# A change to a kernel

A Trainium2 kernel in raw Bass for eight cores. Each change is traced through the code before it is run; then its result is given, and at the end why.

## The inputs

From the reference program:

~~~python
kernel_name = 'mk_seq_postln_d1_jaxref_2048_823dc1'
def setup_inputs(seed: int = 0):
    np.random.seed(seed)
    _w = jnp.asarray
    def _L0_attn_setup():
        import jax, jax.numpy as jnp
        import numpy as np
        import math
        B, T, DIM, NH = (2, 2048, 2048, 16)
        HD = DIM // NH
        def rotate_half(x):
            h = x.shape[-1] // 2
            return jnp.concatenate([-x[..., h:], x[..., :h]], axis=-1)
        def rope_tables(t_len, rot_dim, base=10000.0, dtype=jnp.float32):
            inv_freq = 1.0 / base ** (jnp.arange(0, rot_dim, 2, dtype=dtype) / rot_dim)
            t = jnp.arange(t_len, dtype=dtype)
            ang = jnp.einsum('i,j->ij', t, inv_freq)
            return (jnp.sin(ang), jnp.cos(ang))
        def apply_rope(q, k, sin, cos):
            h = q.shape[-1] // 2
            q1, q2 = (q[..., :h], q[..., h:])
            k1, k2 = (k[..., :h], k[..., h:])
            sin = sin[None, None]
            cos = cos[None, None]
            q1r = q1 * cos + rotate_half(q1) * sin
            k1r = k1 * cos + rotate_half(k1) * sin
            return (jnp.concatenate([q1r, q2], axis=-1), jnp.concatenate([k1r, k2], axis=-1))
        key = jax.random.key(seed)
        ks = jax.random.split(key, 5)
        s = 1.0 / math.sqrt(DIM)
        return {'x': jax.random.normal(ks[0], (B, T, DIM), jnp.float32), 'wq': jax.random.normal(ks[1], (DIM, DIM), jnp.float32) * s, 'wk': jax.random.normal(ks[2], (DIM, DIM), jnp.float32) * s, 'wv': jax.random.normal(ks[3], (DIM, DIM), jnp.float32) * s, 'wo': jax.random.normal(ks[4], (DIM, DIM), jnp.float32) * s}
    _L0_attn_in = _L0_attn_setup()
    def _L0_ffn_setup():
        import jax, jax.numpy as jnp
        import numpy as np
        DIM = 2048
        HID = 5632
        ZERO_POINT = 128.0
        def _qlinear(x, wq, scale):
            W = (wq.astype(jnp.float32) - ZERO_POINT) * scale[:, None]
            return jnp.einsum('bsd,hd->bsh', x, W)
        key = jax.random.key(seed)
        ks = jax.random.split(key, 7)
        B, S = (4, 2048)
        sg = jax.random.uniform(ks[1], (HID,)) * (0.02 / np.sqrt(DIM)) + 0.0001
        su = jax.random.uniform(ks[3], (HID,)) * (0.02 / np.sqrt(DIM)) + 0.0001
        sd = jax.random.uniform(ks[5], (DIM,)) * (0.02 / np.sqrt(HID)) + 0.0001
        return {'x': jax.random.normal(ks[0], (B, S, DIM), dtype=jnp.float32), 'wq_gate': jax.random.randint(ks[2], (HID, DIM), 0, 256, dtype=jnp.int32), 's_gate': sg, 'wq_up': jax.random.randint(ks[4], (HID, DIM), 0, 256, dtype=jnp.int32), 's_up': su, 'wq_down': jax.random.randint(ks[6], (DIM, HID), 0, 256, dtype=jnp.int32), 's_down': sd}
    _L0_ffn_in = _L0_ffn_setup()
    _d = {
        "L0_attn_x": _L0_attn_in["x"],
        "L0_attn_wq": _L0_attn_in["wq"],
        "L0_attn_wk": _L0_attn_in["wk"],
        "L0_attn_wv": _L0_attn_in["wv"],
        "L0_attn_wo": _L0_attn_in["wo"],
        "L0_ffn_wq_gate": _L0_ffn_in["wq_gate"],
        "L0_ffn_s_gate": _L0_ffn_in["s_gate"],
        "L0_ffn_wq_up": _L0_ffn_in["wq_up"],
        "L0_ffn_s_up": _L0_ffn_in["s_up"],
        "L0_ffn_wq_down": _L0_ffn_in["wq_down"],
        "L0_ffn_s_down": _L0_ffn_in["s_down"],
    }
    _x0 = _d["L0_attn_x"]
    _d["L0_attn_x"] = jax.random.normal(jax.random.fold_in(jax.random.key(seed), 1), (8, 2048, 2048), dtype=_x0.dtype)
    del _x0
    return _d
~~~

## The kernel

This version passes the check below. Parts that the changes do not touch are left out, as marked.

~~~python
import math
import numpy as np
import ml_dtypes
import concourse.bass as bass
import concourse.mybir as mybir
from concourse.bass_utils import run_bass_kernel_spmd
F32 = mybir.dt.float32
BF16 = mybir.dt.bfloat16
I32 = mybir.dt.int32
AF = mybir.ActivationFunctionType
AL = mybir.AluOpType
bfdt = ml_dtypes.bfloat16
T = 2048
D = 2048
# ... lines 15 to 17 left out
NT = 16
NDI = 16
NHT = 44
# ... lines 21 to 26 stand in the diff
ARENA_F32_COLS = 53120
KB = 1024
OFF_XT = 0
OFF_WO = 64 * KB
OFF_QT = 96 * KB
# ... lines 32 to 41 left out
OFF_ACCB = 184 * KB
OFF_LROW = 186 * KB
OFF_RB = 190 * KB
OFF_YST = 194 * KB
NW = 5
# ... lines 47 to 64 stand in the diff
OFF_SU = OFF_C + 432
OFF_LQ = OFF_C + 624
# ... lines 67 to 77 left out
def build_program():
    nc = bass.Bass("TRN2", target_bir_lowering=False)
    x_h = nc.dram_tensor("x", [T, D], F32, kind="ExternalInput").ap()
    xT_h = nc.dram_tensor("xT", [D, T], F32, kind="ExternalInput").ap()
    wq_h = nc.dram_tensor("wq_c", [NH, 128, D], F32, kind="ExternalInput").ap()
# ... lines 83 to 90 stand in the diff
    sd_h = nc.dram_tensor("sd_b", [128, 2048], F32, kind="ExternalInput").ap()
    out_h = nc.dram_tensor("out", [T, D], F32, kind="ExternalOutput").ap()
    y_sp = nc.dram_tensor("y_sp", [NH, 128, T], BF16, kind="Internal").ap()
    rl_sp = nc.dram_tensor("rl_sp", [NM, 512], F32, kind="Internal").ap()
    x1f = nc.dram_tensor("x1f", [T, D], F32, kind="Internal").ap()
    x1b = nc.dram_tensor("x1b", [T, D], BF16, kind="Internal").ap()
    r_sp = nc.dram_tensor("r_sp", [T // 2, D], F32, kind="Internal").ap()
# ... lines 98 to 105 left out
    AB = nc.alloc_sbuf_tensor("AB", [128, ARENA_F32_COLS], F32)
    PS = nc.alloc_psum_tensor("PS", [128, 4096], F32)
    ps_ap = PS.ap()
    def f32(off_b, p, cols):
        return AB.ap()[0:p, off_b // 4: off_b // 4 + cols]
    def bf16(off_b, p, cols):
        return AB.ap()[0:p, off_b // 4: off_b // 4 + cols // 2].bitcast(BF16)
    def bank(b, n=1):
        return ps_ap[:, b * 512:(b + n) * 512]
    XT = bf16(OFF_XT, 128, NDI * 2048)
    QT = [bf16(OFF_QT + i * 4096, 128, 2048) for i in range(2)]
    KT = [bf16(OFF_KT + i * 4096, 128, 2048) for i in range(2)]
    V = [bf16(OFF_V + i * 4096, 128, 2048) for i in range(2)]
    VTS = bf16(OFF_VTS, 128, 2048)
    W = [bf16(OFF_W + i * 4096, 128, 2048) for i in range(NW)]
# ... lines 121 to 130 left out
    RB = [f32(OFF_RB + i * 2048, 128, 512) for i in range(2)]
    YST = [bf16(OFF_YST + i * 1024, 128, 512) for i in range(3)]
# ... lines 133 to 157 stand in the diff
    MV2 = [f32(OFF_MV2 + i * 64, 128, 16) for i in range(2)]
# ... lines 159 to 164 stand in the diff
    xt_ld = [sem(f"xt_ld{i}") for i in range(NDI)]
    w_ld = [sem(f"w_ld{i}") for i in range(NW)]
    wo_ld = [sem(f"wo_ld{i}") for i in range(NH)]
    pe_pro = sem("pe_pro"); pe_job = sem("pe_job"); pe_s = sem("pe_s"); pe_pv = sem("pe_pv"); pe_l = sem("pe_l")
    act_pro = sem("act_pro"); act_job = sem("act_job"); act_exp = sem("act_exp"); act_l = sem("act_l")
    dve_k0 = sem("dve_k0"); dve_rp = sem("dve_rp"); dve_rope = sem("dve_rope")
    dve_acc = sem("dve_acc"); dve_r = sem("dve_r"); dve_y = sem("dve_y")
    vt_ld = [sem(f"vt_ld{i}") for i in range(4)]
    lq_ld = [sem(f"lq_ld{i}") for i in range(2)]
    rl_st = [sem(f"rl_st{i}") for i in range(2)]
    rb_ld = [sem(f"rb_ld{i}") for i in range(2)]
# ... lines 176 to 183 stand in the diff
    act_sq = sem("act_sq"); act_no = sem("act_no")
# ... lines 185 to 197 stand in the diff
    def jobs_done_in(s):
        h, r = divmod(s, 32)
        if h >= NH - 1:
            return []
        return [j for j in range(12) if 6 * r <= 16 * j + 15 < 6 * r + 6]
# ... lines 203 to 208 stand in the diff
        @blk.sync
        def _(s_):
# ... lines 211 to 222 left out
            for s in range(NU + 9):
# ... lines 224 to 265 left out
                if s == 508:
# ... lines 267 to 272 stand in the diff
                    s_.dma_start(out=XRS[tt % 2], in_=x_h[(tt + 2) * 128:(tt + 3) * 128, :]).then_inc(x_ld[tt % 2], 16)
                if tt in (4, 8):
                    cq = 2 if tt == 4 else 3
                    s_.wait_ge(pe_o, tt)
                    for i in range(3):
                        s_.wait_ge(y_st[i], y_stored(60 + cq, i))
                    s_.dma_start(out=YTB[cq % 2].rearrange("p (h t) -> p h t", h=NH),
# ... lines 280 to 315 stand in the diff
            for t8 in range(8):
                if t8 >= 2:
                    s_.wait_ge(out_st[t8 % 2], 16 * (t8 // 2))
                s_.dma_start(out=T2[t8 % 2], in_=r_sp[t8 * 128:(t8 + 1) * 128, :]).then_inc(t2_ld[t8 % 2], 16)
                if t8 >= 1:
                    s_.wait_ge(dve_n2, t8)
# ... lines 322 to 330 stand in the diff
                s_.wait_ge(act_n2, tt + 1)
                s_.dma_start(out=out_h[(8 + tt) * 128:(9 + tt) * 128, 1024:2048], in_=R[tt][:, 1024:2048]).then_inc(out_st[3], 16)
            s_.wait_ge(out_st[0], 16 * 4)
            s_.wait_ge(out_st[1], 16 * 4)
# ... lines 335 to 337 left out
        def _(g):
# ... lines 339 to 344 left out
            for hh in range(1, NH):
                for t3 in range(3):
# ... lines 347 to 354 left out
                    src = (wq_h, wk_h, wv_h)[t3]
                    g.dma_start(out=W[wi % NW], in_=src[hh]).then_inc(w_ld[wi % NW], 16)
                if 2 <= hh < 10:
                    g.dma_start(out=WO[hh - 2], in_=wo_h[(hh - 2) * 128:(hh - 1) * 128, :]).then_inc(wo_ld[hh - 2], 16)
# ... lines 359 to 392 stand in the diff
            t.wait_ge(w_ld[1], 16)
            for di in range(NDI):
                t.wait_ge(xt_ld[di], 16)
                for wi in range(2):
                    for c in range(4):
                        mm = t.matmul(bank(4 * wi + c)[:, 0:512], W[wi][:, di * 128:(di + 1) * 128],
# ... lines 399 to 438 left out
            for s in range(NU):
# ... lines 440 to 445 left out
                if h < NH - 1:
                    for f in range(6 * r, 6 * r + 6):
                        j, di = divmod(f, 16)
                        G = 4 + 12 * h + j
# ... lines 450 to 472 left out
            for tt in range(NT):
# ... lines 474 to 483 left out
                for y in range(NH):
                    if tt == 0:
                        t.wait_ge(wo_ld[y], 16)
                    for c in range(4):
                        mm = t.matmul(bank((tt % 2) * 4 + c)[:, 0:512],
                                      YTB[cq % 2][:, y * 512 + (tt % 4) * 128:y * 512 + (tt % 4 + 1) * 128],
                                      WO[y][:, c * 512:(c + 1) * 512],
# ... lines 491 to 524 stand in the diff
                    g_tail = 7 if p == 7 else 10
# ... lines 526 to 532 stand in the diff
                            mm = down(p, h2, tt)
# ... lines 534 to 539 stand in the diff
                        mm.then_inc(pe_wd, 1)
                    t.wait_ge(dve_wq, p * NG + NG)
                    for tt in range(8):
                        for h2 in range(4 * g_tail, NHT):
                            mm = down(p, h2, tt)
                        mm.then_inc(pe_dn, 1)
        @blk.scalar
        def _(sc):
# ... lines 548 to 566 left out
            for s in range(NU):
# ... lines 568 to 570 left out
                for j in jobs_done_in(s):
                    G = 4 + 12 * h + j
# ... lines 573 to 584 left out
            sums_row(NM - 1)
            for tt in range(NT):
                q = tt % 2
# ... lines 588 to 609 stand in the diff
                sc.wait_ge(dve_ag2, 8 + tt + 1)
                sc.activation(SD2[1][:, tt:tt + 1], MV2[1][:, 2 * tt + 1:2 * tt + 2], AF.Sqrt,
                              bias=EPS, scale=1.0).then_inc(act_sq2, 1)
                sc.wait_ge(dve_m2, 1 + tt + 1)
                sc.activation(R[tt][:, 1024:2048], R[tt][:, 1024:2048], AF.Identity,
                              bias=NM2[1][:, tt:tt + 1], scale=RS2[1][:, tt:tt + 1]).then_inc(act_n2, 1)
        @blk.vector
        def _(v):
# ... lines 618 to 657 left out
            for s in range(NU):
# ... lines 659 to 684 left out
                if k == 7 and s >= 15:
# ... lines 686 to 741 stand in the diff
                    n = 8 * p + tt
                    v.wait_ge(pe_dn, n + 1)
                    if 1 <= p < 4:
                        v.wait_ge(r_st[tt], 16 * p)
                    v.tensor_tensor(residual(p, tt), bank(tt)[:, 0:512],
# ... lines 747 to 755 stand in the diff
                def aggregate(p, tt):
# ... lines 757 to 767 stand in the diff
                        if p * NG + gq + 3 < (th + 1) * 4 * NG:
                            wd_dequant(p * NG + gq + 3)
                        if dc >= 1 and gq < 2:
# ... lines 771 to 778 stand in the diff
            def finish_tile(tt):
                v.wait_ge(act_sq2, 1 + tt + 1)
# ... lines 781 to 793 left out
def _host_prep(inputs):
# ... lines 795 to 799 left out
    wg = np.asarray(inputs["L0_ffn_wq_gate"], dtype=np.int32)
    wu = np.asarray(inputs["L0_ffn_wq_up"], dtype=np.int32)
    wd = np.asarray(inputs["L0_ffn_wq_down"], dtype=np.int32)
    sg = np.asarray(inputs["L0_ffn_s_gate"], dtype=np.float32)
    su = np.asarray(inputs["L0_ffn_s_up"], dtype=np.float32)
    sd = np.asarray(inputs["L0_ffn_s_down"], dtype=np.float32)
# ... lines 806 to 815 stand in the diff
        "su_c": np.ascontiguousarray(su.reshape(NHT, 128).T),
        "sd_b": np.ascontiguousarray(np.tile(sd.reshape(1, 2048), (128, 1))),
# ... lines 818 to 830 left out
~~~

## The check

Each version is built for the chip and then run in the instruction-level simulator with its race detector on. The run must end, and the outputs must be finite and agree with the reference within bounds. A version can fail by a data race, a semaphore race, a deadlock, NaN or inf, wrong values, a read of memory that it has not written, or a refusal by the build. The simulator fills memory that was never written with NaN and refuses most reads of bytes that still belong to an earlier tile.

## Change 1, to the kernel above

~~~diff
--- before.py
+++ after.py
@@ -21,6 +21,10 @@
 NG = 11
 NM = 4 * NH
 NU = 8 * NM
+NQ = NHT // 2
+NB = 2 * NQ
+RAW_OF = ((0, 1, 2), (0, 2, 1))
+WD_OF = ((2, 1), (1, 2))
 C_SHIFT = 24.0
 ASCL = 1.0 / math.sqrt(HD)
 EPS = 1e-5
@@ -47,18 +51,24 @@
 NP = 8
 OFF_YTB = 0
 OFF_WOB = 32 * KB
-OFF_X1T = 96 * KB
-OFF_GU = 128 * KB
-OFF_X1O = (192 * KB, 152 * KB)
+OFF_XR = 96 * KB
+OFF_RAW = 128 * KB
+OFF_ROU = (152 * KB, 176 * KB, 184 * KB)
 OFF_XRS = 160 * KB
-OFF_ROU = 176 * KB
-OFF_HT = 0
-OFF_GS = 88 * KB
-OFF_R = 88 * KB
-OFF_WD = 152 * KB
+OFF_E1 = 0
+OFF_E7 = 8 * KB
+OFF_E6 = 16 * KB
+OFF_HT = 24 * KB
+OFF_HT2 = 152 * KB
+OFF_T2 = 152 * KB
+OFF_YZ = (168 * KB, 184 * KB)
+OFF_G = (182 * KB, 174 * KB)
+OFF_S = 176 * KB
+OFF_SUM = (198 * KB, 192 * KB)
 OFF_SD = 168 * KB
 OFF_RR = 176 * KB
 OFF_XC = 192 * KB
+OFF_R = (0, 8 * KB, 16 * KB, 96 * KB, 104 * KB, 112 * KB, 120 * KB, 128 * KB)
 OFF_C = 204 * KB
 OFF_ONB = OFF_C
 OFF_SG = OFF_C + 256
@@ -83,8 +93,8 @@
     wk_h = nc.dram_tensor("wk_c", [NH, 128, D], F32, kind="ExternalInput").ap()
     wv_h = nc.dram_tensor("wv_c", [NH, 128, D], F32, kind="ExternalInput").ap()
     wo_h = nc.dram_tensor("wo_T", [D, D], F32, kind="ExternalInput").ap()
-    wg_h = nc.dram_tensor("wg_c", [NHT, 128, 2048], I32, kind="ExternalInput").ap()
-    wu_h = nc.dram_tensor("wu_c", [NHT, 128, 2048], I32, kind="ExternalInput").ap()
+    wg_h = nc.dram_tensor("wg_c", [NQ, 128, 4096], I32, kind="ExternalInput").ap()
+    wu_h = nc.dram_tensor("wu_c", [NQ, 128, 4096], I32, kind="ExternalInput").ap()
     wd_h = nc.dram_tensor("wd_c", [4 * NG, 128, 2048], I32, kind="ExternalInput").ap()
     sg_h = nc.dram_tensor("sg_c", [128, NHT], F32, kind="ExternalInput").ap()
     su_h = nc.dram_tensor("su_c", [128, NHT], F32, kind="ExternalInput").ap()
@@ -133,25 +143,31 @@
     ONB = bf16(OFF_ONB, 128, 128)
     YTB = [bf16(OFF_YTB + i * 16 * KB, 128, NH * 512) for i in range(2)]
     WO = [bf16(OFF_WO + y * 4096 if y < 8 else OFF_WOB + (y - 8) * 4096, 128, 2048) for y in range(NH)]
-    X1T = bf16(OFF_X1T, 128, NDI * 1024)
+    XR = bf16(OFF_XR, 128, NDI * 1024)
     XRS = [f32(OFF_XRS + i * 8192, 128, 2048) for i in range(2)]
-    ROU = [f32(OFF_ROU + i * 8192, 128, 2048) for i in range(2)]
-    X1O = [f32(OFF_X1O[i], 128, 2048) for i in range(2)]
+    ROU = [f32(OFF_ROU[i], 128, 2048) for i in range(3)]
     BST = [f32(OFF_BST + i * 96, 128, 24) for i in range(2)]
     MV = [f32(OFF_MV + i * 8, 128, 2) for i in range(2)]
     SDV = [f32(OFF_SDV + i * 4, 128, 1) for i in range(2)]
     RS = [f32(OFF_RS + i * 4, 128, 1) for i in range(2)]
     NMR = [f32(OFF_NM + i * 4, 128, 1) for i in range(2)]
-    HT = bf16(OFF_HT, 128, NHT * 1024)
-    GW = [bf16(OFF_GU + i * 8192, 128, 2048) for i in range(3)]
-    UW = [bf16(OFF_GU + i * 8192 + 4096, 128, 2048) for i in range(3)]
-    GS = [f32(OFF_GS + i * 4096, 128, 1024) for i in range(2)]
-    WD = [bf16(OFF_WD + i * 4096, 128, 2048) for i in range(4)]
+    E1 = bf16(OFF_E1, 128, 4096)
+    E6 = bf16(OFF_E6, 128, 4096)
+    E7 = bf16(OFF_E7, 128, 4096)
+    HT = [bf16(OFF_HT + h * 2048 if h < 36 else OFF_HT2 + (h - 36) * 2048, 128, 1024) for h in range(NHT)]
+    RAW = [bf16(OFF_RAW + i * 8192, 128, 4096) for i in range(3)]
+    SUM = [[bf16(OFF_SUM[i] + k * 2048, 128, 1024) for k in range(3)] for i in range(2)]
+    YZ = [f32(OFF_YZ[i], 128, 1536) for i in range(2)]
+    G12 = f32(OFF_G[0], 128, 512)
+    G21 = f32(OFF_G[1], 128, 512)
+    S2 = f32(OFF_S, 128, 512)
+    S5 = f32(OFF_S + 2048, 128, 512)
+    S1 = f32(OFF_S + 4096, 128, 512)
     SDB = f32(OFF_SD, 128, 2048)
     RR = [f32(OFF_RR + i * 2048, 128, 512) for i in range(8)]
-    T2 = [f32(OFF_RR + i * 8192, 128, 2048) for i in range(2)]
-    XC = [f32(OFF_XC + i * 2048, 128, 512) for i in range(4)]
-    R = [f32(OFF_R + i * 8192, 128, 2048) for i in range(8)]
+    T2 = [f32(OFF_T2 + i * 8192, 128, 2048) for i in range(2)]
+    XC = [f32(OFF_XC + i * 2048, 128, 512) for i in range(3)]
+    R = [f32(OFF_R[i], 128, 2048) for i in range(8)]
     SGC = f32(OFF_SG, 128, NHT)
     SUC = f32(OFF_SU, 128, NHT)
     BS2 = [f32(OFF_BS2 + i * 768, 128, 192) for i in range(2)]
@@ -159,6 +175,21 @@
     SD2 = [f32(OFF_SD2 + i * 32, 128, 8) for i in range(2)]
     RS2 = [f32(OFF_RS2 + i * 32, 128, 8) for i in range(2)]
     NM2 = [f32(OFF_NM2 + i * 32, 128, 8) for i in range(2)]
+    def xq(k, j, c0, n):
+        return XR.rearrange("p (d j t) -> p d j t", j=2, t=512)[:, 8 * k + c0:8 * k + c0 + n, j, :]
+    def eq(e, c0, n):
+        return e.rearrange("p (d t) -> p d t", t=512)[:, c0:c0 + n, :]
+    def raw(th, b):
+        return RAW[RAW_OF[th][b % 3]]
+    def wd(gi):
+        th = gi // (4 * NG)
+        return RAW[WD_OF[th][gi % 4 // 2]][:, gi % 2 * 2048:(gi % 2 + 1) * 2048]
+    def raw_count(th, b):
+        i = RAW_OF[th][b % 3]
+        n = b // 3 + 1
+        if th == 1:
+            n += len([c for c in range(NB) if RAW_OF[0][c % 3] == i])
+        return n
     def sem(name):
         return nc.alloc_semaphore(name)
     c_tab = sem("c_tab")
@@ -176,8 +207,8 @@
     y_st = [sem(f"y_st{i}") for i in range(3)]
     yt_ld = [sem(f"yt_ld{i}") for i in range(2)]
     x_ld = [sem(f"x_ld{i}") for i in range(2)]
-    x1f_st = [sem(f"x1f_st{i}") for i in range(2)]
-    x1b_st = [sem(f"x1b_st{i}") for i in range(2)]
+    x1f_st = [sem(f"x1f_st{i}") for i in range(3)]
+    x1b_st = [sem(f"x1b_st{i}") for i in range(3)]
     x1t_ld = [sem(f"x1t_ld{i}") for i in range(NDI)]
     pe_o = sem("pe_o")
     dve_ra = sem("dve_ra"); dve_st = sem("dve_st"); dve_ag = sem("dve_ag"); dve_rs = sem("dve_rs"); dve_nm = sem("dve_nm")
@@ -185,13 +216,14 @@
     gu_ld = [sem(f"gu_ld{i}") for i in range(3)]
     wd_ld = [sem(f"wd_ld{i}") for i in range(4)]
     sd_ld = sem("sd_ld")
-    xc_ld = [sem(f"xc_ld{i}") for i in range(4)]
+    xc_ld = [sem(f"xc_ld{i}") for i in range(3)]
     r_st = [sem(f"r_st{i}") for i in range(8)]
     t2_ld = [sem(f"t2_ld{i}") for i in range(2)]
     out_st = [sem(f"out_st{i}") for i in range(4)]
+    pool_t = sem("pool_t"); pool_v = sem("pool_v")
     pe_gu = sem("pe_gu"); pe_wd = sem("pe_wd"); pe_dn = sem("pe_dn")
-    act_sil = sem("act_sil"); act_sq2 = sem("act_sq2"); act_n2 = sem("act_n2")
-    dve_dq = sem("dve_dq"); dve_ht = sem("dve_ht"); dve_wq = sem("dve_wq"); dve_de = sem("dve_de"); dve_ad = sem("dve_ad")
+    act_s = sem("act_s"); act_sil = sem("act_sil"); act_sq2 = sem("act_sq2"); act_n2 = sem("act_n2")
+    dve_e = sem("dve_e"); dve_dq = sem("dve_dq"); dve_yz = sem("dve_yz"); dve_cc = sem("dve_cc"); dve_ht = sem("dve_ht"); dve_wq = sem("dve_wq"); dve_de = sem("dve_de"); dve_ad = sem("dve_ad")
     dve_s2 = sem("dve_s2"); dve_ag2 = sem("dve_ag2"); dve_r2 = sem("dve_r2"); dve_m2 = sem("dve_m2"); dve_n2 = sem("dve_n2")
     def job_at(s):
         return 4 + 12 * (s // 32) + (6 * (s % 32)) // 16
@@ -203,6 +235,8 @@
     def l_bank(m):
         s = 8 * m + 9
         return 7 - job_at(s) % 2 if s < 32 * (NH - 1) else 6 + m % 2
+    def x1_stored(tiles, i):
+        return 16 * len([t for t in range(tiles) if t % 3 == i])
     def y_stored(m, i):
         return 16 * len([q for q in range(m + 1) if q % 3 == i])
     with nc.Block() as blk:
@@ -267,6 +301,7 @@
                     s_.wait_ge(dve_rope, 5 + 2 * (NH - 1))
                     for tt in range(2):
                         s_.dma_start(out=XRS[tt], in_=x_h[tt * 128:(tt + 1) * 128, :]).then_inc(x_ld[tt], 16)
+            tr_order = [k * 8 + d for d in range(8) for k in range(2)]
             for tt in range(NT):
                 if tt + 2 < NT:
                     s_.wait_ge(dve_ra, tt + 1)
@@ -280,36 +315,37 @@
                                  in_=y_sp[:, :, cq * 512:(cq + 1) * 512].rearrange("h p t -> p h t")
                                  ).then_inc(yt_ld[cq % 2], 16)
                 s_.wait_ge(act_no, tt + 1)
-                s_.dma_start(out=x1f[tt * 128:(tt + 1) * 128, :], in_=X1O[tt % 2]).then_inc(x1f_st[tt % 2], 16)
+                s_.dma_start(out=x1f[tt * 128:(tt + 1) * 128, :], in_=ROU[tt % 3]).then_inc(x1f_st[tt % 3], 16)
                 if tt == 9:
-                    s_.wait_ge(x1b_st[0], 16 * 4)
-                    s_.wait_ge(x1b_st[1], 16 * 4)
+                    for i in range(3):
+                        s_.wait_ge(x1b_st[i], x1_stored(8, i))
                 if 9 <= tt <= 14:
-                    for di in range(3 * (tt - 9), min(3 * (tt - 9) + 3, NDI)):
-                        s_.dma_start_transpose(X1T[:, di * 1024:(di + 1) * 1024],
+                    for di in tr_order[3 * (tt - 9):3 * (tt - 9) + 3]:
+                        s_.dma_start_transpose(XR[:, di * 1024:(di + 1) * 1024],
                                                x1b[0:1024, di * 128:(di + 1) * 128]).then_inc(x1t_ld[di], 16)
-            s_.dma_start(out=SDB, in_=sd_h).then_inc(sd_ld, 16)
-            s_.wait_ge(x1f_st[0], 16 * 8)
-            s_.wait_ge(x1f_st[1], 16 * 8)
-            s_.wait_ge(x1b_st[0], 16 * 8)
-            s_.wait_ge(x1b_st[1], 16 * 8)
-            for n in range(4):
-                s_.dma_start(out=XC[n], in_=x1f[n * 128:(n + 1) * 128, 0:512]).then_inc(xc_ld[n], 16)
+            for i in range(3):
+                s_.wait_ge(x1f_st[i], x1_stored(NT, i))
+                s_.wait_ge(x1b_st[i], x1_stored(NT, i))
             def xc_load(n):
                 th, q = divmod(n, 32)
                 dc, tt = divmod(q, 8)
                 tg = th * 8 + tt
-                s_.dma_start(out=XC[n % 4], in_=x1f[tg * 128:(tg + 1) * 128, dc * 512:(dc + 1) * 512]
-                             ).then_inc(xc_ld[n % 4], 16)
-            s_.wait_ge(pe_gu, 2 * NHT)
-            for di in range(NDI):
-                s_.dma_start_transpose(X1T[:, di * 1024:(di + 1) * 1024],
+                s_.dma_start(out=XC[n % 3], in_=x1f[tg * 128:(tg + 1) * 128, dc * 512:(dc + 1) * 512]
+                             ).then_inc(xc_ld[n % 3], 16)
+            s_.wait_ge(pe_gu, 7 * NB)
+            for di in tr_order:
+                s_.dma_start_transpose(XR[:, di * 1024:(di + 1) * 1024],
                                        x1b[1024:2048, di * 128:(di + 1) * 128]).then_inc(x1t_ld[di], 16)
+            s_.wait_ge(dve_ht, 4 * NQ)
+            s_.dma_start(out=SDB, in_=sd_h).then_inc(sd_ld, 16)
+            for n in range(3):
+                xc_load(n)
             for n in range(32):
                 dc, tt = divmod(n, 8)
                 s_.wait_ge(dve_ad, n + 1)
                 s_.dma_start(out=r_sp[tt * 128:(tt + 1) * 128, dc * 512:(dc + 1) * 512], in_=RR[tt]).then_inc(r_st[tt], 16)
-                xc_load(n + 4)
+                if n + 3 < 32:
+                    xc_load(n + 3)
             for tt in range(8):
                 s_.wait_ge(r_st[tt], 16 * 4)
             s_.wait_ge(dve_s2, 32)
@@ -322,9 +358,14 @@
                     s_.dma_start(out=out_h[(t8 - 1) * 128:t8 * 128, :], in_=T2[(t8 - 1) % 2]).then_inc(out_st[(t8 - 1) % 2], 16)
             s_.wait_ge(dve_n2, 8)
             s_.dma_start(out=out_h[7 * 128:8 * 128, :], in_=T2[1]).then_inc(out_st[1], 16)
-            for n in range(32, 60):
+            s_.wait_ge(pe_gu, 14 * NB)
+            s_.wait_ge(dve_ht, 8 * NQ)
+            s_.dma_start(out=SDB, in_=sd_h).then_inc(sd_ld, 16)
+            for n in range(32, 35):
+                xc_load(n)
+            for n in range(32, 61):
                 s_.wait_ge(dve_ad, n + 1)
-                xc_load(n + 4)
+                xc_load(n + 3)
             for tt in range(8):
                 s_.wait_ge(dve_n2, 8 + tt + 1)
                 s_.dma_start(out=out_h[(8 + tt) * 128:(9 + tt) * 128, 0:1024], in_=R[tt][:, 0:1024]).then_inc(out_st[2], 16)
@@ -359,34 +400,51 @@
             g.wait_ge(pe_job, 184)
             for y in range(8, NH):
                 g.dma_start(out=WO[y], in_=wo_h[y * 128:(y + 1) * 128, :]).then_inc(wo_ld[y], 16)
-            def gu_load(i):
-                g.dma_start(out=GW[i % 3], in_=wg_h[i % NHT]).then_inc(gu_ld[i % 3], 16)
-                g.dma_start(out=UW[i % 3], in_=wu_h[i % NHT]).then_inc(gu_ld[i % 3], 16)
+            def raw_load(th, b):
+                src = (wg_h, wu_h)[b % 2]
+                g.dma_start(out=raw(th, b), in_=src[b // 2]).then_inc(gu_ld[RAW_OF[th][b % 3]], 16)
+            def wd_load(gi):
+                g.dma_start(out=wd(gi), in_=wd_h[gi % (4 * NG)]).then_inc(wd_ld[gi % 4], 16)
             for tt in range(NT):
                 g.wait_ge(act_no, tt + 1)
-                g.dma_start(out=x1b[tt * 128:(tt + 1) * 128, :], in_=X1O[tt % 2]).then_inc(x1b_st[tt % 2], 16)
+                g.dma_start(out=x1b[tt * 128:(tt + 1) * 128, :], in_=ROU[tt % 3]).then_inc(x1b_st[tt % 3], 16)
                 if tt == 2:
-                    for i in range(3):
-                        gu_load(i)
+                    for b in range(3):
+                        raw_load(0, b)
             for th in range(2):
-                for i in (range(3, NHT + 3) if th == 0 else range(NHT + 3, 2 * NHT)):
-                    g.wait_ge(pe_gu, 2 * (i - 3) + 2)
-                    gu_load(i)
-                    if i == th * NHT + 30:
-                        if th == 0:
-                            g.wait_ge(x1f_st[1], 16 * 8)
-                            g.wait_ge(x1b_st[1], 16 * 8)
-                        else:
-                            g.wait_ge(pe_dn, 32)
-                        for gi in range(th * 4 * NG, th * 4 * NG + 4):
-                            g.dma_start(out=WD[gi % 4], in_=wd_h[gi % (4 * NG)]).then_inc(wd_ld[gi % 4], 16)
+                for b in range(NB):
+                    n = th * NB + b
+                    if 3 <= b + 2 < NB:
+                        g.wait_ge(pe_gu, 7 * n)
+                        raw_load(th, b + 2)
+                    elif th == 1 and b == 0:
+                        g.wait_ge(pe_dn, 32)
+                        raw_load(1, 2)
+                    elif b == NB - 2:
+                        g.wait_ge(pe_gu, 7 * n)
+                        wd_load(4 * NG * th)
+                        wd_load(4 * NG * th + 1)
+                    g.wait_ge(act_s, 3 * n + 2)
+                    g.tensor_tensor(S2, S2, S5, AL.add).then_inc(pool_t, 1)
+                    g.wait_ge(dve_yz, n + 1)
+                    g.wait_ge(act_s, 3 * n + 3)
+                    g.tensor_tensor(YZ[b % 2][:, 1024:1536], YZ[b % 2][:, 0:512], S1, AL.add).then_inc(pool_v, 1)
+                g.wait_ge(pe_gu, 7 * NB * (th + 1))
+                wd_load(4 * NG * th + 2)
+                wd_load(4 * NG * th + 3)
                 for gi in range(th * 4 * NG + 4, (th + 1) * 4 * NG):
                     po, go = divmod(gi - 4, NG)
                     if go == NG - 1:
                         g.wait_ge(pe_dn, 8 * (po + 1))
                     else:
                         g.wait_ge(pe_wd, (NG - 1) * po + go + 1)
-                    g.dma_start(out=WD[gi % 4], in_=wd_h[gi % (4 * NG)]).then_inc(wd_ld[gi % 4], 16)
+                    wd_load(gi)
+                    if gi == 36:
+                        g.wait_ge(pe_gu, 7 * (NB - 1))
+                        raw_load(1, 0)
+                if th == 0:
+                    g.wait_ge(pe_wd, 3 * (NG - 1) + 9)
+                    raw_load(1, 1)
         @blk.tensor
         def _(t):
             t.wait_ge(w_ld[0], 16)
@@ -491,34 +549,67 @@
                                       start=(y == 0), stop=(y == NH - 1))
                 mm.then_inc(pe_o, 1)
             for th in range(2):
-                for ht in range(NHT):
-                    i = th * NHT + ht
-                    par = i % 2
-                    t.wait_ge(dve_dq, i + 1)
-                    if i < 2:
-                        t.wait_ge(dve_ra, 15 + i)
-                    elif ht < 2:
-                        t.wait_ge(dve_de, 28 + 4 * ht)
+                for b in range(NB):
+                    n = th * NB + b
+                    first = th == 0 and b < 2
+                    base = 4 * (b % 2)
+                    rw, sm = raw(th, b), SUM[b % 2]
+                    t.wait_ge(dve_dq, 5 * n + 5)
+                    if first:
+                        t.wait_ge(dve_ra, 15 + b)
+                    elif b < 2:
+                        t.wait_ge(dve_de, 28 + 4 * b)
                     else:
-                        t.wait_ge(dve_ht, i - 1)
-                    for di in range(NDI):
-                        if ht == 0:
+                        t.wait_ge(dve_cc, n - 1)
+                        if b % 2 == 0:
+                            t.wait_ge(act_sil, 4 * (n // 2))
+                        else:
+                            t.wait_ge(dve_ht, 4 * (n // 2))
+                    for di in range(8):
+                        if b == 0:
                             t.wait_ge(x1t_ld[di], 16 * (th + 1))
-                        for c in range(2):
-                            mm = t.matmul(bank(par * 4 + c)[:, 0:512], GW[i % 3][:, di * 128:(di + 1) * 128],
-                                          X1T[:, di * 1024 + c * 512:di * 1024 + (c + 1) * 512],
-                                          start=(di == 0), stop=(di == NDI - 1))
+                        mm = t.matmul(bank(base)[:, 0:512], sm[0][:, di * 128:(di + 1) * 128],
+                                      XR[:, di * 1024:di * 1024 + 512], start=(di == 0), stop=(di == 7))
                     mm.then_inc(pe_gu, 1)
-                    for di in range(NDI):
-                        for c in range(2):
-                            mm = t.matmul(bank(par * 4 + 2 + c)[:, 0:512], UW[i % 3][:, di * 128:(di + 1) * 128],
-                                          X1T[:, di * 1024 + c * 512:di * 1024 + (c + 1) * 512],
-                                          start=(di == 0), stop=(di == NDI - 1))
+                    for di in range(8):
+                        if b == 0:
+                            t.wait_ge(x1t_ld[8 + di], 16 * (th + 1))
+                        mm = t.matmul(bank(base + 1)[:, 0:512], sm[1][:, di * 128:(di + 1) * 128],
+                                      XR[:, (8 + di) * 1024 + 512:(9 + di) * 1024], start=(di == 0), stop=(di == 7))
+                    mm.then_inc(pe_gu, 1)
+                    if b == 0:
+                        t.wait_ge(dve_e, 10 * th + 4)
+                    for di in range(8):
+                        mm = t.matmul(bank(base + 2)[:, 0:512], sm[2][:, di * 128:(di + 1) * 128],
+                                      E1[:, di * 512:(di + 1) * 512], start=(di == 0), stop=(di == 7))
+                    mm.then_inc(pe_gu, 1)
+                    if b == 0:
+                        t.wait_ge(dve_e, 10 * th + 6)
+                    t.wait_ge(act_s, 3 * n + 1)
+                    for di in range(8):
+                        mm = t.matmul(bank(base)[:, 0:512], rw[:, 2048 + di * 128:2048 + (di + 1) * 128],
+                                      XR[:, (8 + di) * 1024:(8 + di) * 1024 + 512], start=False, stop=(di == 7), skip_group_check=True)
+                    mm.then_inc(pe_gu, 1)
+                    if b == 0:
+                        t.wait_ge(dve_e, 10 * th + 10)
+                    t.wait_ge(act_s, 3 * n + 2)
+                    for di in range(8):
+                        mm = t.matmul(bank(base + 1)[:, 0:512], rw[:, 3072 + di * 128:3072 + (di + 1) * 128],
+                                      XR[:, di * 1024 + 512:(di + 1) * 1024], start=False, stop=(di == 7), skip_group_check=True)
+                    mm.then_inc(pe_gu, 1)
+                    t.wait_ge(act_s, 3 * n + 3)
+                    for di in range(8):
+                        mm = t.matmul(bank(base + 2)[:, 0:512], rw[:, 1024 + di * 128:1024 + (di + 1) * 128],
+                                      E6[:, di * 512:(di + 1) * 512], start=False, stop=(di == 7), skip_group_check=True)
+                    mm.then_inc(pe_gu, 1)
+                    for di in range(8):
+                        mm = t.matmul(bank(base + 3)[:, 0:512], rw[:, di * 128:(di + 1) * 128],
+                                      E7[:, di * 512:(di + 1) * 512], start=(di == 0), stop=(di == 7))
                     mm.then_inc(pe_gu, 1)
                 def down(p, h2, tt):
                     gi = p * NG + h2 // 4
-                    return t.matmul(bank(tt)[:, 0:512], HT[:, h2 * 1024 + tt * 128:h2 * 1024 + (tt + 1) * 128],
-                                    WD[gi % 4][:, (h2 % 4) * 512:(h2 % 4 + 1) * 512],
+                    return t.matmul(bank(tt)[:, 0:512], HT[h2][:, tt * 128:(tt + 1) * 128],
+                                    wd(gi)[:, (h2 % 4) * 512:(h2 % 4 + 1) * 512],
                                     start=(h2 == 0), stop=(h2 == NHT - 1))
                 for dc in range(4):
                     p = th * 4 + dc
@@ -526,7 +617,9 @@
                     t.wait_ge(dve_wq, p * NG + 1)
                     for tt in range(8):
                         if dc == 0:
-                            t.wait_ge(dve_ht, NHT * (th + 1) - (1 if tt < 4 else 0))
+                            t.wait_ge(act_sil, 4 * NQ * (th + 1))
+                            t.wait_ge(dve_cc, NB * (th + 1) - (1 if tt < 4 else 0))
+                            t.wait_ge(dve_ht, 4 * NQ * (th + 1) - (4 if tt < 4 else 2))
                         else:
                             t.wait_ge(dve_de, 8 * (p - 1) + tt + 1)
                         for h2 in range(4):
@@ -534,6 +627,8 @@
                     mm.then_inc(pe_wd, 1)
                     for gq in range(1, g_tail):
                         t.wait_ge(dve_wq, p * NG + gq + 1)
+                        if dc == 0 and gq == 5:
+                            t.wait_ge(dve_ht, 4 * NQ * (th + 1))
                         for h2 in range(4 * gq, 4 * gq + 4):
                             for tt in range(8):
                                 mm = down(p, h2, tt)
@@ -588,22 +683,42 @@
                 sc.wait_ge(dve_ag, tt + 1)
                 sc.activation(SDV[q], MV[q][:, 1:2], AF.Sqrt, bias=EPS, scale=1.0).then_inc(act_sq, 1)
                 sc.wait_ge(dve_nm, tt + 1)
-                if tt == 0:
-                    for i in range(3):
-                        sc.wait_ge(y_st[i], y_stored(NM - 1, i))
-                if tt >= 2:
-                    sc.wait_ge(x1f_st[q], 16 * (tt // 2))
-                    sc.wait_ge(x1b_st[q], 16 * (tt // 2))
-                sc.activation(X1O[q], ROU[q], AF.Identity, bias=NMR[q], scale=RS[q]).then_inc(act_no, 1)
+                sc.activation(ROU[tt % 3], ROU[tt % 3], AF.Identity, bias=NMR[q], scale=RS[q]).then_inc(act_no, 1)
+            def product_copy(n, k, dst, col):
+                sc.wait_ge(pe_gu, 7 * n + k)
+                if n >= 1:
+                    if k == 1:
+                        sc.wait_ge(dve_yz, n)
+                    elif k == 2:
+                        sc.wait_ge(pool_t, n)
+                    else:
+                        sc.wait_ge(pool_v, n)
+                sc.copy(dst, bank(4 * (n % 2) + col)[:, 0:512]).then_inc(act_s, 1)
+            sc.wait_ge(x1f_st[1], x1_stored(14, 1))
+            sc.wait_ge(x1b_st[1], x1_stored(14, 1))
             for th in range(2):
-                for ht in range(NHT):
-                    i = th * NHT + ht
-                    sc.wait_ge(pe_gu, 2 * i + 1)
-                    if i >= 2:
-                        sc.wait_ge(dve_ht, i - 1)
-                    sc.activation(GS[i % 2], bank((i % 2) * 4, 2)[:, 0:1024], AF.Silu,
-                                  bias=0.0, scale=SGC[:, ht:ht + 1]).then_inc(act_sil, 1)
-                    if th == 1 and ht == 2:
+                for q in range(NQ):
+                    n = th * NB + 2 * q
+                    ht0, ht1 = q, q + NQ
+                    product_copy(n, 1, S2, 0)
+                    product_copy(n, 2, S5, 1)
+                    product_copy(n, 3, S1, 2)
+                    sc.wait_ge(dve_yz, n + 1)
+                    if n >= 2:
+                        sc.wait_ge(dve_ht, 2 * n - 2)
+                    sc.activation(G21, bank(0)[:, 0:512], AF.Silu, bias=0.0,
+                                  scale=SGC[:, ht1:ht1 + 1]).then_inc(act_sil, 1)
+                    sc.activation(G12, bank(1)[:, 0:512], AF.Silu, bias=0.0,
+                                  scale=SGC[:, ht0:ht0 + 1]).then_inc(act_sil, 1)
+                    product_copy(n + 1, 1, S2, 0)
+                    sc.wait_ge(dve_cc, n + 1)
+                    sc.activation(YZ[0][:, 512:1024], YZ[0][:, 512:1024], AF.Silu, bias=0.0,
+                                  scale=SGC[:, ht1:ht1 + 1]).then_inc(act_sil, 1)
+                    sc.activation(YZ[0][:, 1024:1536], YZ[0][:, 1024:1536], AF.Silu, bias=0.0,
+                                  scale=SGC[:, ht0:ht0 + 1]).then_inc(act_sil, 1)
+                    product_copy(n + 1, 2, S5, 1)
+                    product_copy(n + 1, 3, S1, 2)
+                    if th == 1 and q == 1:
                         sc.wait_ge(dve_ag2, 8)
                         sc.activation(SD2[0], MV2[0][:, 1:16:2], AF.Sqrt, bias=EPS, scale=1.0).then_inc(act_sq2, 1)
             for tt in range(8):
@@ -686,56 +801,119 @@
                     y_scale((s - 15) // 8)
             recip(NM - 1)
             y_scale(NM - 1)
-            def gu_dequant(i):
-                v.wait_ge(gu_ld[i % 3], 32 * (i // 3 + 1))
-                v.tensor_scalar(GW[i % 3], GW[i % 3], -128.0, None, AL.add)
-                v.tensor_scalar(UW[i % 3], UW[i % 3], -128.0, None, AL.add).then_inc(dve_dq, 1)
+            def w_sums(th, b):
+                n = th * NB + b
+                rw, sm = raw(th, b), SUM[b % 2]
+                v.wait_ge(gu_ld[RAW_OF[th][b % 3]], 16 * raw_count(th, b))
+                v.tensor_scalar(rw, rw, -128.0, None, AL.add).then_inc(dve_dq, 1)
+                if n >= 2:
+                    v.wait_ge(pe_gu, 7 * (n - 1))
+                v.wait_ge(dve_dq, 5 * n + 1)
+                v.tensor_tensor(sm[0], rw[:, 1024:2048], rw[:, 2048:3072], AL.add).then_inc(dve_dq, 1)
+                v.tensor_tensor(sm[1], rw[:, 0:1024], rw[:, 3072:4096], AL.add).then_inc(dve_dq, 1)
+                v.tensor_tensor(sm[2], rw[:, 3072:4096], rw[:, 2048:3072], AL.add).then_inc(dve_dq, 1)
+                v.wait_ge(dve_dq, 5 * n + 4)
+                v.tensor_tensor(rw[:, 0:2048], rw[:, 0:2048], rw[:, 2048:4096], AL.subtract).then_inc(dve_dq, 1)
             def wd_dequant(gi):
                 v.wait_ge(wd_ld[gi % 4], 16 * (gi // 4 + 1))
-                v.tensor_scalar(WD[gi % 4], WD[gi % 4], -128.0, None, AL.add).then_inc(dve_wq, 1)
+                v.tensor_scalar(wd(gi), wd(gi), -128.0, None, AL.add).then_inc(dve_wq, 1)
+            def e_sums_a(th, c0):
+                for di in range(c0, c0 + 4):
+                    v.wait_ge(x1t_ld[di], 16 * (th + 1))
+                    v.wait_ge(x1t_ld[8 + di], 16 * (th + 1))
+                v.tensor_tensor(eq(E1, c0, 4), xq(0, 0, c0, 4), xq(1, 1, c0, 4), AL.add).then_inc(dve_e, 1)
+                v.tensor_tensor(eq(E7, c0, 4), xq(1, 0, c0, 4), xq(1, 1, c0, 4), AL.add).then_inc(dve_e, 1)
+                v.wait_ge(dve_e, 10 * th + 2 + 3 * c0 // 4)
+                v.tensor_tensor(xq(1, 0, c0, 4), xq(1, 0, c0, 4), xq(0, 0, c0, 4), AL.subtract).then_inc(dve_e, 1)
+            def e_sums_b(th):
+                for c0 in (0, 4):
+                    v.tensor_tensor(eq(E6, c0, 4), xq(0, 0, c0, 4), xq(0, 1, c0, 4), AL.add).then_inc(dve_e, 1)
+                v.wait_ge(dve_e, 10 * th + 8)
+                for c0 in (0, 4):
+                    v.tensor_tensor(xq(0, 1, c0, 4), xq(0, 1, c0, 4), xq(1, 1, c0, 4), AL.subtract).then_inc(dve_e, 1)
             for tt in range(NT):
                 q = tt % 2
                 v.wait_ge(pe_o, tt + 1)
                 v.wait_ge(x_ld[q], 16 * (tt // 2 + 1))
-                if tt >= 2:
-                    v.wait_ge(act_no, tt - 1)
-                v.tensor_tensor(ROU[q], bank(q * 4, 4)[:, 0:2048], XRS[q], AL.add).then_inc(dve_ra, 1)
+                if tt >= 3:
+                    v.wait_ge(x1f_st[tt % 3], x1_stored(tt, tt % 3))
+                    v.wait_ge(x1b_st[tt % 3], x1_stored(tt, tt % 3))
+                v.tensor_tensor(ROU[tt % 3], bank(q * 4, 4)[:, 0:2048], XRS[q], AL.add).then_inc(dve_ra, 1)
+                if tt == 15:
+                    e_sums_b(0)
                 v.wait_ge(dve_ra, tt + 1)
                 for c in range(4):
-                    v.bn_stats(BST[q][:, 6 * c:6 * c + 6], ROU[q][:, c * 512:(c + 1) * 512]).then_inc(dve_st, 1)
+                    v.bn_stats(BST[q][:, 6 * c:6 * c + 6], ROU[tt % 3][:, c * 512:(c + 1) * 512]).then_inc(dve_st, 1)
                 v.wait_ge(dve_st, 4 * (tt + 1))
                 v.bn_aggr(MV[q], BST[q]).then_inc(dve_ag, 1)
                 v.wait_ge(act_sq, tt + 1)
                 v.reciprocal(RS[q], SDV[q]).then_inc(dve_rs, 1)
                 v.wait_ge(dve_rs, tt + 1)
                 v.scalar_tensor_tensor(NMR[q], MV[q][:, 0:1], -1.0, RS[q], AL.mult, AL.mult).then_inc(dve_nm, 1)
+                if tt == 12:
+                    for i in range(3):
+                        v.wait_ge(y_st[i], y_stored(NM - 1, i))
+                    w_sums(0, 0)
                 if tt == 13:
-                    gu_dequant(0)
-                    gu_dequant(1)
+                    w_sums(0, 1)
+                    e_sums_a(0, 0)
+                if tt == 14:
+                    e_sums_a(0, 4)
             for th in range(2):
-                for ht in range(NHT):
-                    i = th * NHT + ht
-                    v.wait_ge(act_sil, i + 1)
-                    v.wait_ge(pe_gu, 2 * i + 2)
-                    v.scalar_tensor_tensor(HT[:, ht * 1024:(ht + 1) * 1024], bank((i % 2) * 4 + 2, 2)[:, 0:1024],
-                                           SUC[:, ht:ht + 1], GS[i % 2], AL.mult, AL.mult).then_inc(dve_ht, 1)
-                    if ht + 2 < NHT:
-                        gu_dequant(i + 2)
-                    if th == 1 and ht == 3:
+                for b in range(NB):
+                    n = th * NB + b
+                    q = b // 2
+                    ht0, ht1 = q, q + NQ
+                    base = 4 * (b % 2)
+                    yz = YZ[b % 2]
+                    if 1 <= b < NB - 1:
+                        w_sums(th, b + 1)
+                    if th == 0 and b == 1:
+                        v.wait_ge(x1f_st[2], x1_stored(15, 2))
+                        v.wait_ge(x1b_st[2], x1_stored(15, 2))
+                    if th == 0 and b == 28:
+                        v.wait_ge(x1f_st[0], x1_stored(NT, 0))
+                        v.wait_ge(x1b_st[0], x1_stored(NT, 0))
+                    if th == 1 and b == 28:
+                        v.wait_ge(out_st[0], 16 * 4)
+                        v.wait_ge(out_st[1], 16 * 4)
+                    v.wait_ge(pe_gu, 7 * n + 5)
+                    v.wait_ge(pool_t, n + 1)
+                    v.tensor_tensor(yz[:, 0:1024].rearrange("p (k t) -> p k t", k=2),
+                                    bank(base, 2).rearrange("p (k t) -> p k t", k=2),
+                                    S2.unsqueeze(1).to_broadcast([128, 2, 512]), AL.subtract).then_inc(dve_yz, 1)
+                    if b % 2 == 1:
+                        v.wait_ge(act_sil, 2 * n)
+                        v.scalar_tensor_tensor(HT[ht0][:, 512:1024], bank(5)[:, 0:512], SUC[:, ht0:ht0 + 1], G12,
+                                               AL.mult, AL.mult).then_inc(dve_ht, 1)
+                        v.scalar_tensor_tensor(HT[ht1][:, 0:512], bank(4)[:, 0:512], SUC[:, ht1:ht1 + 1], G21,
+                                               AL.mult, AL.mult).then_inc(dve_ht, 1)
+                    v.wait_ge(pe_gu, 7 * n + 7)
+                    v.wait_ge(pool_v, n + 1)
+                    v.wait_ge(dve_yz, n + 1)
+                    v.tensor_tensor(yz[:, 512:1536], bank(base + 2, 2)[:, 0:1024], yz[:, 512:1536],
+                                    AL.add).then_inc(dve_cc, 1)
+                    if b % 2 == 1:
+                        v.wait_ge(act_sil, 2 * n + 2)
+                        v.wait_ge(dve_cc, n + 1)
+                        v.scalar_tensor_tensor(HT[ht1][:, 512:1024], yz[:, 512:1024], SUC[:, ht1:ht1 + 1],
+                                               YZ[0][:, 512:1024], AL.mult, AL.mult).then_inc(dve_ht, 1)
+                        v.scalar_tensor_tensor(HT[ht0][:, 0:512], yz[:, 1024:1536], SUC[:, ht0:ht0 + 1],
+                                               YZ[0][:, 1024:1536], AL.mult, AL.mult).then_inc(dve_ht, 1)
+                    if th == 1 and b == 3:
                         v.wait_ge(act_sq2, 1)
                         v.reciprocal(RS2[0], SD2[0]).then_inc(dve_r2, 1)
                         v.wait_ge(dve_r2, 1)
                         v.scalar_tensor_tensor(NM2[0], MV2[0][:, 0:16:2], -1.0, RS2[0], AL.mult, AL.mult
                                                ).then_inc(dve_m2, 1)
                         v.wait_ge(dve_m2, 1)
-                    if th == 1 and 5 <= ht < 21 and ht % 2 == 1:
-                        t8 = (ht - 5) // 2
+                    if th == 1 and 4 <= b < 20 and b % 2 == 0:
+                        t8 = (b - 4) // 2
                         v.wait_ge(t2_ld[t8 % 2], 16 * (t8 // 2 + 1))
                         v.tensor_scalar(T2[t8 % 2], T2[t8 % 2], RS2[0][:, t8:t8 + 1], NM2[0][:, t8:t8 + 1],
                                         AL.mult, AL.add).then_inc(dve_n2, 1)
-                    if ht == 40:
-                        for gi in range(th * 4 * NG, th * 4 * NG + 3):
-                            wd_dequant(gi)
+                for gi in range(th * 4 * NG, th * 4 * NG + 3):
+                    wd_dequant(gi)
                 def residual(p, tt):
                     return RR[tt] if p < 4 else R[tt][:, (p % 4) * 512:(p % 4 + 1) * 512]
                 def evict(p, tt):
@@ -747,9 +925,9 @@
                                     SDB[:, (p % 4) * 512:(p % 4 + 1) * 512], AL.mult).then_inc(dve_de, 1)
                 def add_stats(p, tt):
                     n = 8 * p + tt
-                    v.wait_ge(xc_ld[n % 4], 16 * (n // 4 + 1))
+                    v.wait_ge(xc_ld[n % 3], 16 * (n // 3 + 1))
                     v.wait_ge(dve_de, n + 1)
-                    v.tensor_tensor(residual(p, tt), residual(p, tt), XC[n % 4], AL.add).then_inc(dve_ad, 1)
+                    v.tensor_tensor(residual(p, tt), residual(p, tt), XC[n % 3], AL.add).then_inc(dve_ad, 1)
                     v.wait_ge(dve_ad, n + 1)
                     o = tt * 24 + (p % 4) * 6
                     v.bn_stats(BS2[p // 4][:, o:o + 6], residual(p, tt)).then_inc(dve_s2, 1)
@@ -757,11 +935,16 @@
                     v.wait_ge(dve_s2, 8 * p + tt + 1)
                     v.bn_aggr(MV2[p // 4][:, 2 * tt:2 * tt + 2], BS2[p // 4][:, tt * 24:tt * 24 + 24]
                               ).then_inc(dve_ag2, 1)
-                if th == 0:
-                    v.wait_ge(sd_ld, 16)
+                v.wait_ge(sd_ld, 16 * (th + 1))
                 for dc in range(4):
                     p = th * 4 + dc
                     for gq in range(NG):
+                        if p == 2 and gq in (4, 6):
+                            e_sums_a(1, 2 * gq - 8)
+                        if p == 2 and gq == 8:
+                            e_sums_b(1)
+                        if p == 3 and gq == 8:
+                            w_sums(1, 0)
                         if gq == 10 and p < 7:
                             for tt in range(8):
                                 evict(p, tt)
@@ -771,8 +954,7 @@
                             for tt in range(4 * gq, 4 * gq + 4):
                                 add_stats(p - 1, tt)
                     if p == 3:
-                        gu_dequant(NHT)
-                        gu_dequant(NHT + 1)
+                        w_sums(1, 1)
                         for tt in range(8):
                             add_stats(3, tt)
                             aggregate(3, tt)
@@ -806,10 +988,15 @@
     def wblk(w, n):
         return np.ascontiguousarray(
             w.T.reshape(NDI, 128, n, 128).transpose(2, 1, 0, 3).reshape(n, 128, D))
+    def wpair(w):
+        b = wblk(w, NHT)
+        lo, hi = b[:NQ], b[NQ:]
+        return np.ascontiguousarray(np.concatenate(
+            [lo[:, :, 1024:], hi[:, :, :1024], hi[:, :, 1024:], lo[:, :, :1024]], axis=2))
     shared = {
         "wq_c": wblk(wq, NH), "wk_c": wblk(wk, NH), "wv_c": wblk(wv, NH),
         "wo_T": np.ascontiguousarray(wo.T),
-        "wg_c": wblk(wg, NHT), "wu_c": wblk(wu, NHT),
+        "wg_c": wpair(wg), "wu_c": wpair(wu),
         "wd_c": np.ascontiguousarray(
             wd.T.reshape(NG, 4, 128, 4, 512).transpose(3, 0, 2, 1, 4).reshape(4 * NG, 128, 2048)),
         "sg_c": np.ascontiguousarray(sg.reshape(NHT, 128).T),
~~~

### Trace

1. Hunks in the diff's order.
- Constants: NQ=22, NB=44, RAW_OF, WD_OF. The SBUF offsets are re-laid: XR, RAW, ROU, E1/E6/E7, HT split, T2, YZ, G, S, SUM, R. OFF_SD, OFF_RR and OFF_XC keep 168, 176 and 192 KB.
- `wg_h`/`wu_h` become [22,128,4096].
- Views: three ROU, SUM 2x3, YZ, G12/G21, S2/S5/S1, three XC; helpers `raw`, `wd`, `raw_count`.
- Semaphores: x1f_st/x1b_st of three, xc_ld of three, pool_t, pool_v, act_s, dve_e, dve_yz, dve_cc.
- SP: ROU stores, transposes in `tr_order`, SDB loaded per half, XC in three slots.
- Pool: raw and wd loads, two adds per block. PE: seven products per block in banks base..base+3. ACT: in-place norm, product copies, Silu. DVE: `w_sums`, `e_sums_*`, yz/cc combines. Host: `wpair`.

2. Byte map in KB: E1 0-8, E7 8-16, E6 16-24, HT 24-96, XR 96-128, RAW 128-152, HT2 152-168, YZ[0] 168-174, G21 174-176, S2 176-178, S5 178-180, S1 180-182, G12 182-184, YZ[1] 184-190, SUM[1] 192-198, SUM[0] 198-204, C at 204. These phase buffers are disjoint. The down phase uses SDB 168-176, RR[0..7] 176-192 and XC[0..2] 192-198. So YZ[0]/G21 share SDB's bytes, S/G12/YZ[1] share RR's, and SUM[1] shares all of XC's. Each phase change needs waits, in both directions.

3. ROU with three slots. At tt=3 DVE rewrites ROU[0] after `x1_stored(3, 0)` = 16 on both store semaphores, so the tt=0 stores are complete. The ACT norm is in place after `dve_nm`, which follows bn_stats. At tt=15, slot 0 has earlier tiles 0,3,6,9,12: 80 is waited. Closed.

4. RAW slots and counts. In th=0, b=3 reuses RAW[0]; its load is issued at Pool's b=1 after `pe_gu, 7 * n` = 7, all products of block 0. th=0 uses RAW[0] 15 times, RAW[1] 15, RAW[2] 14, which `raw_count` adds for th=1. wd 0 and 1 go to RAW[2] at b=42 after pe_gu 294, which covers block 41, its last user. wd 2 and 3 go to RAW[1] after pe_gu 308, covering block 43. `raw_load(1, 0)` into RAW[0] waits 301, covering block 42. `raw_load(1, 1)` into RAW[2] waits pe_wd 39: p=3, gq=8, gi=41, the last RAW[2] user. `raw_load(1, 2)` waits pe_dn 32. All loads are covered.

5. Pool/ACT/DVE loop, n=0 and n=2. ACT writes S2, S5, S1 (act_s 1,2,3). Pool adds at act_s 2; DVE combines at pool_t 1. ACT's next S2 write waits dve_yz n, S5 waits pool_t n, S1 waits pool_v n. G21 at n=2 waits dve_ht 2, the two reads of G12/G21 in block 1. The Pool operands are all in SBUF, as they must be, since the Trainium skill bars GpSimd from PSUM. YZ[0] is rewritten by DVE after its own reads of it, which wait act_sil 2n+2. Closed within a half.

6. PSUM. The fourth product reopens bank base with `start=False` after act_s 3n+1, when the ACT copy has finished. In between, PE writes base+1 and base+2, separate banks, so the base bits stay set and the sum accumulates, as the Trainium skill's PSUM page states for a matmul without first_mm. Block n+2 waits dve_cc n+1 and act_sil or dve_ht for its parity. No conflict inside a half.

7. E sums at the first half: `e_sums_a(0, 0)` at tt=13 writes in 0-16 KB, YTB[0]. PE then uses cq=3, YTB[1]; DVE has waited pe_o 14. E6 at 16-24 KB is written after pe_o 16. Closed. In the second half they run at p=2 after the transposes, gated by x1t_ld 32. The transposes wait pe_gu 308. Closed.

8. First crossing, gate/up to down: `xc_load(0)` follows `s_.wait_ge(dve_ht, 4 * NQ)` = 88. That count implies block 43's products done, so SUM[1] is free. SDB is loaded at the same point, after all reads of YZ[0]. Closed.

9. Second crossing, down to th=1. Does `w_sums(1, 0)` at p=3, gq=8 hurt XC? It writes SUM[0], 198-204 KB; XC ends at 198. No.

10. Does `w_sums(1, 1)` hurt XC? b=1 gives `SUM[b % 2]` = SUM[1], 192-198 KB, exactly XC[0], XC[1], XC[2]. The order in the code is:
`if p == 3:` / `w_sums(1, 1)` / `for tt in range(8):` / `add_stats(3, tt)`.
add_stats(3, 0) is n=24 and reads XC[0] after xc_ld[0] reaches 16*9 = 144. That load is issued by SP at its n=21 trip, after dve_ad 22, during p=3 gq=1. Loads 25 and 26 follow dve_ad 23 and 24. So the p=3 residual rows are being loaded, or already sit, in the three slots when DVE writes the sums.

11. Could some wait order it? `w_sums(1, 1)` waits gu_ld[2], `pe_gu` 7*44 = 308 and dve_dq. gu_ld comes from Pool, pe_gu from PE; neither follows SP's XC DMAs. The last xc_ld waits by DVE were for n=21, 22, 23. Hence the DMA writes of n=24, 25, 26 and the DVE writes of `sm[0..2]` touch the same bytes with no order. Even if the DMAs land first, add_stats reads weight sums in place of x1. Then load 27 into XC[0], issued after dve_ad 25, lands on SUM[1] before or during PE's read in block 1, with no order against that read either. The fault is on every schedule.

12. Is there a second collision, S2 against RR[0]? ACT's `product_copy(44, 1, S2, 0)` waits pe_gu 309 and dve_yz 44. PE's block 44 waits `dve_dq` 225 (w_sums(1, 0)), `dve_de` 28 and x1t_ld. dve_de 28 says only that p=3 tiles 0-3 are evicted. RR[0] then still holds the p=3 residual for add_stats(3, 0) and the r_sp store. Nothing in ACT's stream waits on dve_ad or r_st there. ACT's write at 176-178 KB is unordered with DVE's read and write of RR[0] and with the DMA store; S5 and S1 hit RR[1] and RR[2] the same way.

13. Remaining crossings, briefly: T2 at 152-168 KB is loaded after dve_s2 32, by which time down p=3 is finished; HT2 in th=1 first gets written at b=29, after the b=28 waits on out_st 64. SDB's second load waits dve_ht 176. Those close. No cyclic wait showed in the Pool, PE and DVE order around p=3.

14. Ranking: both faults lie at the change from the first half's down projection to the second half's gate/up. The SUM[1]/XC overlap is certain: unordered SP DMA writes against DVE writes, and the S/RR overlap is unordered too. The values would also be wrong, but the race detector meets the unordered accesses before any output comparison. The forecast is a data race.

Verdict before the run: it fails with a data race (chance of passing: 4 in 100).

### Result

The version failed with a data race.

~~~text
RaceCondition: Single-core race (core 0)
WRITE(AB) without proper synchronization with prior op WRITE(AB) that updates xc_ld2 to 144, but this WRITE only waited on xc_ld2 >= 128. The prior op is SDMA packets on HWDGE queue of SP (qSPDynamicHW) engines 0,1,2,3,4,5,6,7,8,9,10,11,12,13,14,15 (#444 on engine 0).
Prior Instruction I-1055 :  SP DMACopy out=[dt.float32@AB_set+50176:[[53120, 128], [1, 512]]] in=[dt.float32@x1f_set+525824:[[2048, 128], [1, 512]]] queue=qSPDynamicHW mode=Copy oob_is_err=True cce_op=AluOpType.bypass single_packet=False ant_dge_precooked=True  update:S[xc_ld2]+=16
Current Instruction I-26176 : DVE TensorTensor out=[dt.bfloat16@AB_set+100352:[[106240, 128], [1, 1024]]] in=[dt.bfloat16@AB_set+76800:[[106240, 128], [1, 1024]], dt.bfloat16@AB_set+75776:[[106240, 128], [1, 1024]]] op=AluOpType.add  update:S[dve_dq]++1
~~~

## Trying a fix

Steps 10 and 11 found this: `I-1055` is load n=26 (x1f tile 2, column 1536) into XC[2], making `xc_ld2` 144; `I-26176` is `sm[2]` of `w_sums(1, 1)`, at 196 KB. DVE's 128 was for n=23. The sums must follow every `add_stats(3, tt)`. Step 12's RR overlap needs `dve_s2` and `r_st` waits too.

~~~diff
--- before.py
+++ after.py
@@ -701,4 +701,8 @@
                     n = th * NB + 2 * q
                     ht0, ht1 = q, q + NQ
+                    if th == 1 and q == 0:
+                        sc.wait_ge(dve_s2, 32)
+                        for tt in range(4):
+                            sc.wait_ge(r_st[tt], 16 * 4)
                     product_copy(n, 1, S2, 0)
                     product_copy(n, 2, S5, 1)
@@ -955,8 +959,10 @@
                                 add_stats(p - 1, tt)
                     if p == 3:
-                        w_sums(1, 1)
                         for tt in range(8):
                             add_stats(3, tt)
                             aggregate(3, tt)
+                        w_sums(1, 1)
+                        for tt in range(4, 7):
+                            v.wait_ge(r_st[tt], 16 * 4)
             def finish_tile(tt):
                 v.wait_ge(act_sq2, 1 + tt + 1)
~~~

All 32 XC loads are waited for and read before SUM[1] is written. ACT waits for the RR[0] to RR[3] reads and stores before S2, S5, S1 and G12; DVE waits for RR[4] to RR[6] before YZ[1], and Pool follows through `dve_yz`. The residual stores need no second-half product, so no cycle arises. Left risks are a later race in the second half, which has not yet run, and the accuracy of the bf16 sums. Chance of passing: 72 in 100.

The patched version passed the check.

The run confirms that the patched order passes; the patched version was not run on a chip. The patch cures the fault. "The sums must follow every `add_stats(3, tt)`" holds only while they stay in SUM[1]. The patch gives up having block 1's sums ready before those adds. `dve_s2` 32 is more than ACT needs: 28 covers tiles 0 to 3. No run tested the `dve_s2` and `r_st` waits alone, so their need rests on the code. By the code, not all of them are needed: `add_stats(3, 7)` waits for load 31, which SP issues after the stores from RR[0] to RR[4] on the same engines. With `dve_s2` 32 in ACT, the `r_st` waits on rows 0 to 3 therefore add no order, and neither does DVE's wait on row 4. With 28 in its place, the stores from RR[1] and RR[2] would still need a wait before S5 and S1.

## Why change 1 failed

The rule, from the Trainium skill's DMA page, is that a DMA's write is ordered by a wait for its own full count, or for the full count of a later DMA of the same queue on the same SDMA engines. DVE had neither for the reported load. Before the change the early step was `gu_dequant` in place at 128-152 KB, apart from XC at 192-200 KB, so no early write met a residual load.

A chip would be harmed (not run): even if the loads land first, DVE overwrites x1 rows that `add_stats(3, 0..2)` then adds.

The trace in hindsight. The forecast was right. Steps 10 and 11 decided it. Step 11 is too broad about loads 24 and 25. Before `w_sums(1, 1)`, `evict(3, 7)` waits for `r_st[7]` 48, the store of SP's n=23 trip. SP issues that store after loads 24 and 25, on the same 16 engines, and its increments land only after the earlier writes of each engine. So those two loads have landed, and of the three only load 26, issued after that store, is unordered; this agrees with the message naming `sm[2]` and not the earlier `sm[0]` or `sm[1]`. XC[0] and XC[1] are still overwritten before `add_stats` reads them, so step 11's point about wrong values stands for all three slots.

Step 12's second fault, with PE's gate at only `dve_de` 28, was not reported by the failing run. The trace did not follow G12 and YZ[1], which lie on RR[3] and RR[4..6]. Their first writes in the second half come after `add_stats(3, 7)`, whose wait for load 31 also covers the p=3 `r_sp` stores from RR[3] and RR[4]. By the code, nothing in the failing version makes the first writes of YZ[1] wait for the stores from RR[5] and RR[6]. The patched version waits for `r_st` 64 on rows 0 to 3 in ACT and on rows 4 to 6 in DVE, so it lacks both overlaps. No deciding step rested on left-out lines.

To carry over. When a change lets the next phase's first blocks be prepared before the last phase's final rows are consumed, map each early write to bytes and check it against every DMA load into those bytes, issued already or still to come, and against every read or store of those rows that has not finished.
